# A change to a kernel

A Trainium2 kernel in raw Bass. Each change is traced through the code before it is run; then its result is given, and at the end why.

## The inputs

From the reference program:

~~~python
kernel_name = 'mk_xattn_ffn_d2_seqx_r8_d050d2'
~~~

The reference program's inputs, by name, type and shape:

~~~text
x: float32 [16, 128, 128]
ctx_1024: float32 [16, 128, 128]
fside_BxSx4_0: float32 [16, 128, 4]
L0_xattn_Wq: float32 [1024, 128]
L0_xattn_bq: float32 [1024]
L0_xattn_Wk: float32 [1024, 128]
L0_xattn_bk: float32 [1024]
L0_xattn_Wv: float32 [1024, 128]
L0_xattn_bv: float32 [1024]
L0_xattn_Wo: float32 [128, 1024]
L0_xattn_bo: float32 [128]
L0_xattn_Wg: float32 [16, 8]
L0_xattn_bg: float32 [16]
L0_ffn_w1: float32 [512, 128]
L0_ffn_b1: float32 [512]
L0_ffn_w2: float32 [128, 512]
L0_ffn_b2: float32 [128]
L1_xattn_igate_kernel: float32 [384, 8]
L1_xattn_igate_bias: float32 [8]
L1_xattn_fgate_kernel: float32 [384, 8]
L1_xattn_fgate_bias: float32 [8]
L1_ffn_router_w: float32 [128, 16]
L1_ffn_gate_w: float32 [16, 128, 64]
L1_ffn_up_w: float32 [16, 128, 64]
L1_ffn_down_w: float32 [16, 64, 128]
L1_ffn_shared_gate_w: float32 [128, 128]
L1_ffn_shared_up_w: float32 [128, 128]
L1_ffn_shared_down_w: float32 [128, 128]
~~~

## The kernel

This version passes the check below. Parts that the changes do not touch are left out, as marked.

~~~python
from contextlib import ExitStack
import math
import concourse.bass as bass
from concourse import mybir
F32 = mybir.dt.float32
BF16 = mybir.dt.bfloat16
F16 = mybir.dt.float16
ALU = mybir.AluOpType
ACT = mybir.ActivationFunctionType
AX = mybir.AxisListType
P = 128
B = 16
# ... lines 13 to 24 left out
H1 = 8
HW1 = P // H1
GH1 = H1 // 2
STACK = 3 * HW1
# ... lines 29 to 43 left out
def after(eng, sem, value):
    if isinstance(value, int) and value <= 0:
        return
    eng.wait_ge(sem, value)
class Order:
    def __init__(self, sem):
        self.eng, self.sem, self.n = None, sem, 0
    def on(self, eng):
        self.eng = eng
        return self
    def add(self, ins):
        self.n += 1
        ins.then_inc(self.sem, 1)
    def sync(self):
        self.eng.wait_ge(self.sem, self.n)
# ... lines 59 to 61 left out
def over_batches(eng, slots):
    for b in range(2):
        slots(b, b, 0)
    for half in range(2):
        with eng.Fori(0, 3) as i:
# ... lines 67 to 72 left out
def build(nc, T, out, stage):
    ctx = ExitStack()
    with ctx:
        def sb(name, shape, dt=F32, where=ctx):
            return where.enter_context(nc.sbuf_tensor(name, shape, dt))
        x_sb = sb("x_sb", [P, B, P])
        ctx_sb = sb("ctx_sb", [P, B, P])
        ctxT2 = sb("ctxT2", [P, 2, B, P], F16)
        ident = sb("ident", [P, P])
        identb = sb("identb", [P, P], BF16)
        bnst = sb("bnst", [P, B, 6])
        mv = sb("mv", [P, B, 2])
        rstd = sb("rstd", [P, B])
        steps = dict(dve=Order(ctx.enter_context(nc.semaphore("dve_order"))),
                     pool=Order(ctx.enter_context(nc.semaphore("pool_order"))),
                     asked=ctx.enter_context(nc.semaphore("sqrt_asked")),
                     shift=sb("ln_shift", [P, B]),
                     shift_ready=ctx.enter_context(nc.semaphore("ln_shift_ready")),
                     dve_xn=ctx.enter_context(nc.semaphore("dve_xn")),
# ... lines 92 to 94 left out
        later = dict(
# ... lines 96 to 105 left out
            moe_w2=sb("moe_w2", [P, 3, 2, NC, P], F16),
            rw2=sb("rw2", [P, 2, E1], F16),
            rowmax=sb("rowmax", [P, B, 1]),
            gk=sb("gk", [P, 3, 2, H1]),
            gb=sb("gb", [P, 2, H1]),
# ... lines 111 to 116 left out
            q_ready=ctx.enter_context(nc.semaphore("ffn_q_ready")),
        )
        for_attention = ExitStack()
        with for_attention:
            attention_phases(nc, T, sb, for_attention, x_sb, ctx_sb, ctxT2, ident, identb, bnst, mv, rstd,
                             later, steps)
        for name, shape, dt in (("order_i", [P, E1], mybir.dt.int32), ("desc", [P, E1], F32),
                                ("coefT", [P, B, P], BF16), ("spread", [P, EC, 2, FX], BF16)):
            later[name] = sb(name, shape, dt)
        with ExitStack() as for_mlstm:
            ahead = dict(
# ... lines 128 to 139 stand in the diff
                                ahead)
        if stage >= 4:
            with ExitStack() as scope:
                moe_phase(nc, sb, scope, x_sb, ident, identb, bnst, mv, rstd, steps, later, out)
        else:
            s_out = ctx.enter_context(nc.semaphore("s_out"))
            with nc.Block() as block:
                @block.sync
                def _(sp):
                    sp.dma_start(out.rearrange("b s d -> s b d"), x_sb[:]).then_inc(s_out, 16)
                    sp.wait_ge(s_out, 16)
def attention_phases(nc, T, sb, scope, x_sb, ctx_sb, ctxT2, ident, identb, bnst, mv, rstd, later, steps):
    buf = dict(
        xT2=sb("xT2", [P, 2, B, P], F16, scope),
        wT2=sb("wT2", [P, 3, 2, CH, P], F16, scope),
        woT=sb("woT", [P, CH, P], F32, scope),
        kron2=sb("kron2", [P, 2, H0, GN], F16, scope),
        spin=sb("spin", [P, B, P], F16, scope),
        spun=sb("spun", [P, 2, H0, P], F16, scope),
# ... lines 159 to 168 left out
        emb2=sb("emb2", [P, 2, 2, NG, P], F16, scope),
        vx2=sb("vx2", [P, 2, 2, H0, DK + 1], F16, scope),
    )
    with ExitStack() as prep:
        prepare_phase(nc, T, sb, prep, x_sb, ctx_sb, ctxT2, ident, identb, bnst, mv, rstd, steps, **buf)
    with ExitStack() as loop:
        attention_loop(nc, T, sb, loop, x_sb, ctxT2, identb, ident, bnst, mv, later, steps, **buf)
def prepare_phase(nc, T, sb, scope, x_sb, ctx_sb, ctxT2, ident, identb, bnst, mv, rstd, steps,
# ... lines 177 to 184 left out
    place = sb("place", [P, B, 4], F32, scope)
# ... lines 186 to 210 left out
    spin_hi = sb("spin_hi", [P, 2 * P], F16, scope)
    spin2 = sb("spin2", [P, 2 * P], F16, scope)
# ... lines 213 to 217 left out
    mix_hi = sb("mix_hi", [P, H0, TERMS], F16, scope)
    mix2 = sb("mix2", [P, H0, TERMS], F16, scope)
    mixer = sb("mixer", [P, H0, HALF, TERMS], F16, scope)
    spun_hi = sb("spun_hi", [P, 4, 4 * P], F16, scope)
# ... lines 222 to 227 left out
        sem(n) for n in ("x_in", "ctx_in", "wo_in", "box_in", "wgh_in", "bias_in"))
# ... lines 229 to 231 left out
        sem(n) for n in ("lnshift_ready", "xn_dve", "xn_act", "xn_pool"))
    boxes_ready, repeat_ready, kinds_ready, beta_psum, beta_ready, picked_psum, picked_read, sizes_ready = (
        sem(n) for n in ("boxes_ready", "repeat_ready", "kinds_ready", "beta_psum", "beta_ready", "picked_psum", "picked_read", "sizes_ready"))
    tr_psum, hi_ready, lo_ready, wo_ready = sem("tr_psum"), sem("hi_ready"), sem("lo_ready"), sem("wo_ready")
    dist_ready, square_ready, clip_ready, log_ready, frac_ready, wave_ready, emb_hi, bias_psum, biasT_ready, bo_psum = (
        sem(n) for n in ("dist_ready", "square_ready", "clip_ready", "log_ready", "frac_ready", "wave_ready",
                         "emb_hi", "bias_psum", "biasT_ready", "bo_psum"))
    phase_ready, sizes_psum, angle_ready, rounds_ready, spin_ready, spin_floor, spin_hi_ready, spin2_ready = (
        sem(n) for n in ("phase_ready", "sizes_psum", "angle_ready", "rounds_ready", "spin_ready", "spin_floor",
                         "spin_hi_ready", "spin2_ready"))
    wider_ready, wider_psum, mix_read, mix2_ready, mixer_ready, spun_psum, spun_hi_ready, spun_ready, wgp_ready = (
        sem(n) for n in ("wider_ready", "wider_psum", "mix_read", "mix2_ready", "mixer_ready", "spun_psum",
                         "spun_hi_ready", "spun_ready", "wgp_ready"))
    XN_ACT, XN_POOL = 1, 1
    XN_DVE = 4 - XN_ACT - XN_POOL
    def halves(n):
        if n < 4:
            return ctxT2[:, 0, 4 * n:4 * n + 4], ctxT2[:, 1, 4 * n:4 * n + 4], 1.0
# ... lines 250 to 261 left out
    def columns_of_places():
        return place[:, :, 0:2].unsqueeze(3).to_broadcast([P, B, 2, GN])
    def spun_bank(c):
        return psB[:, c % 4].rearrange("p (j h) m -> p j (h m)", j=2)
    with nc.Block() as block:
        @block.sync
        def _(sp):
            sp.dma_start(box[:], T["fside_BxSx4_0"].rearrange("b s c -> s b c")).then_inc(box_in, 16)
            sp.dma_start(x_sb[:], T["x"].rearrange("b s d -> s b d")).then_inc(x_in, 16)
            sp.dma_start(ctx_sb[:], T["ctx_1024"].rearrange("b s d -> s b d")).then_inc(ctx_in, 16)
            for k, name in enumerate(("L0_xattn_Wq", "L0_xattn_Wk", "L0_xattn_Wv")):
                sp.dma_start(raw[:, k], T[name].rearrange("(c p) d -> p c d", p=P)).then_inc(w_in[k], 16)
            sp.dma_start(raw[:, 3], T["L0_xattn_Wo"].rearrange("p (c d) -> p c d", d=P)).then_inc(wo_in, 16)
        @block.scalar
        def _(act):
            act.dma_start(wgh[:, 0:8], T["L0_xattn_Wg"]).then_inc(wgh_in, 16)
            with nc.allow_non_contiguous_dma(reason="16 words of bg, once"):
                act.dma_start(wgh[:, 8:9], T["L0_xattn_bg"].rearrange("(h o) -> h o", o=1)).then_inc(wgh_in, 16)
            nc.scalar.preload_act_table(ACT.Ln)
            act.wait_ge(boxes_ready, 1)
            nc.scalar.copy(half_of_kinds(0), columns_of_places()).then_inc(kinds_ready, 1)
            def beta_out(t):
                act.wait_ge(beta_psum, t + 1)
                nc.scalar.copy(beta[:, 4 * t:4 * t + 4], psB[:, t]).then_inc(beta_ready, 1)
# ... lines 286 to 296 left out
            def evacuate(n):
                act.wait_ge(tr_psum, n + 1)
                hi, _, up = halves(n)
# ... lines 300 to 304 left out
            def spun_high(c):
# ... lines 306 to 308 left out
                nc.scalar.copy(spun_hi[:, c % 4], psB[:, c % 4].rearrange("p a m -> p (a m)")
# ... lines 310 to 313 left out
            nc.scalar.activation(rstd[:], rstd[:], ACT.Sqrt).then_inc(steps["given"], 1)
# ... lines 315 to 324 left out
            for t in range(4):
                b = 4 * t + 3
                nc.scalar.activation(xn[:, b], x_sb[:, b], ACT.Identity, bias=lnshift[:, b:b + 1],
                                     scale=rstd[:, b:b + 1]).then_inc(xn_act, 1)
# ... lines 329 to 335 left out
            nc.scalar.copy(spin_hi[:], angle[:]).then_inc(spin_hi_ready, 1)
            nc.scalar.preload_act_table(ACT.Exp)
            act.wait_ge(wave_ready, 1)
            nc.scalar.copy(emb2[:, 0, 0], wave[:, 0]).then_inc(emb_hi, 1)
# ... lines 340 to 346 left out
        def _(pool):
# ... lines 348 to 374 left out
            for t in range(4):
                b = 4 * t + 2
                g.tensor_scalar(xn[:, b], x_sb[:, b], mv[:, b, 0:1], rstd[:, b:b + 1],
                                ALU.subtract, ALU.mult).then_inc(xn_pool, 1)
# ... lines 379 to 390 left out
        def _(dve):
# ... lines 392 to 463 left out
            v.tensor_scalar(rstd[:], mv[:, :, 1], LN_EPS, None, ALU.add).then_inc(steps["asked"], 1)
# ... lines 465 to 481 left out
            def low_half(n):
                dve.wait_ge(hi_ready, n + 1)
                hi, lo, up = halves(n)
                v.scalar_tensor_tensor(out=lo, in0=psT[:, n % 3], scalar=up, in1=hi, op0=ALU.mult,
                                       op1=ALU.subtract).then_inc(lo_ready, 1)
# ... lines 487 to 504 left out
            v.scalar_tensor_tensor(out=rounds[:], in0=rounds[:], scalar=ROUND, in1=turned[:], op0=ALU.subtract,
                                   op1=ALU.subtract).then_inc(rounds_ready, 1)
# ... lines 507 to 511 left out
            v.scalar_tensor_tensor(out=flat(whole[:].rearrange("p b g m -> p (b g) m")),
                                   in0=flat(whole[:].rearrange("p b g m -> p (b g) m")), scalar=ROUND,
                                   in1=flat(turns[:].rearrange("p b g m -> p (b g) m")), op0=ALU.subtract,
                                   op1=ALU.subtract).then_inc(frac_ready, 1)
            for t in range(4):
                for b in range(4 * t, 4 * t + XN_DVE):
                    v.tensor_scalar(xn[:, b], x_sb[:, b], mv[:, b, 0:1], rstd[:, b:b + 1],
                                    ALU.subtract, ALU.mult).then_inc(xn_dve, 1)
# ... lines 520 to 540 left out
        def _(pe):
# ... lines 542 to 565 left out
            nc.tensor.transpose(wgp_psum, wgk[:].rearrange("h k n -> h (k n)"),
                                ident[0:H0, 0:H0]).then_inc(wider_psum, 1)
# ... lines 568 to 589 left out
            nc.tensor.transpose(psA[:, 3, 0:3 * CH], biases[:], ident[0:3 * CH, 0:3 * CH]).then_inc(bias_psum, 1)
# ... lines 591 to 624 left out
def attention_loop(nc, T, sb, scope, x_sb, ctxT2, identb, ident, bnst, mv, later, steps,
# ... lines 626 to 645 left out
    qp_psum, q_ready, kp_psum, k_ready, vp_psum, vhi_ready, v_ready = (
        sem(n) for n in ("qp_psum", "q_ready", "kp_psum", "k_ready", "vp_psum", "vhi_ready", "v_ready"))
    max_psum, negmax_ready, score_psum, prob_ready, geo_psum, gprob_ready, gphi_ready, gplo_ready = (
        sem(n) for n in ("max_psum", "negmax_ready", "score_psum", "prob_ready", "geo_psum", "gprob_ready",
                         "gphi_ready", "gplo_ready"))
    pv_psum, rsum_ready, att_ready, attT_psum, attT_ready, op_psum, x1_ready, stat_ready = (
        sem(n) for n in ("pv_psum", "rsum_ready", "att_ready", "attT_psum", "attT_ready", "op_psum",
                         "x1_ready", "stat_ready"))
    dist_ready, square_ready, clip_ready, log_ready, turns_ready, whole_ready, frac_ready = (
        sem(n) for n in ("geo_dist_ready", "geo_square_ready", "geo_clip_ready", "geo_log_ready", "geo_turns_ready", "geo_whole_ready",
                         "geo_frac_ready"))
# ... lines 657 to 671 left out
    with nc.Block() as block:
        @block.sync
        def _(sp):
            ffn_in, moe_in, moe_w = later["ffn_in"], later["moe_in"], later["moe_w"]
            sp.dma_start(later["w1"][:], T["L0_ffn_w1"].rearrange("(c p) d -> p c d", p=P)).then_inc(ffn_in, 16)
            sp.dma_start(later["w2"][:], T["L0_ffn_w2"].rearrange("p (c d) -> p c d", d=P)).then_inc(ffn_in, 16)
            with nc.allow_non_contiguous_dma(reason="640 words of biases, once"):
                sp.dma_start(later["b1"][:], T["L0_ffn_b1"].rearrange("(c p) -> p c", p=P)).then_inc(ffn_in, 16)
                sp.dma_start(later["b2"][:], T["L0_ffn_b2"].rearrange("(p o) -> p o", o=1)).then_inc(ffn_in, 16)
            sp.dma_start(later["rw"][:], T["L1_ffn_router_w"]).then_inc(moe_in, 16)
            for k, name in enumerate(("gate", "up")):
                sp.dma_start(moe_w[:, k, 0:EC].rearrange("p c (two f) -> p (c two) f", two=2),
                             T[f"L1_ffn_{name}_w"].rearrange("e p f -> p e f")).then_inc(moe_in, 16)
                sp.dma_start(moe_w[:, k, EC], T[f"L1_ffn_shared_{name}_w"]).then_inc(moe_in, 16)
            sp.dma_start(moe_w[:, 2, 0:EC], T["L1_ffn_down_w"].rearrange("e f d -> (e f) d")
                         .rearrange("(c p) d -> p c d", p=P)).then_inc(moe_in, 16)
            sp.dma_start(moe_w[:, 2, EC], T["L1_ffn_shared_down_w"]).then_inc(moe_in, 16)
        @block.gpsimd
        def _(pool):
# ... lines 691 to 693 left out
            def low_emb(g, par):
                pool.wait_ge(emb_hi, g)
                gated()
                nc.gpsimd.tensor_tensor(emb2[:, par, 1], wave[:, par], emb2[:, par, 0],
                                        ALU.subtract).then_inc(emb_lo_odd if par else emb_lo_even, 2)
            def low_gprob(b, u):
                pool.wait_ge(gphi_ready, UN * b + u + 1)
                gated()
                nc.gpsimd.tensor_tensor(gprob2[:, u % 2, 1], gprob[:, u % 2], gprob2[:, u % 2, 0],
                                        ALU.subtract).then_inc(gplo_ready, 1)
# ... lines 704 to 865 left out
        def _(act):
# ... lines 867 to 872 left out
            def v_hi(b, par, half):
                act.wait_ge(vp_psum, 2 * b + half + 1)
                after(act, pv_psum, UN * (b - 1))
                nc.scalar.copy(vx2[:, par, 0, 8 * half:8 * half + 8, 0:DK],
                               aux[half][:].rearrange("p a m -> p (a m)").rearrange("p (h e) -> p h e", e=DK)
                               ).then_inc(vhi_ready, 1)
            def attT_out(b, half, frm):
                act.wait_ge(attT_psum, 2 * b + half + 1)
                after(act, op_psum, b)
                nc.scalar.copy(attT[:, 4 * half:4 * half + 4], aux[frm][:]).then_inc(attT_ready, 1)
            def gprob_hi(b, u):
                act.wait_ge(gprob_ready, UN * b + u + 1)
                after(act, pv_psum, UN * b + u - 1)
                nc.scalar.copy(gprob2[:, u % 2, 0], gprob[:, u % 2]).then_inc(gphi_ready, 1)
# ... lines 887 to 900 left out
            def high_emb(g, par):
                after(act, wave_ready, g - 1)
                after(act, geo_psum, UN * (g - 1))
                nc.scalar.copy(emb2[:, par, 0], wave[:, par]).then_inc(emb_hi, 1)
# ... lines 905 to 954 left out
        def _(dve):
# ... lines 956 to 980 left out
            def v_lo(b, par, half):
                dve.wait_ge(vhi_ready, 2 * b + half + 1)
                v.tensor_tensor(vx2[:, par, 1, 8 * half:8 * half + 8, 0:DK],
                                aux[half][:].rearrange("p a m -> p (a m)").rearrange("p (h e) -> p h e", e=DK),
                                vx2[:, par, 0, 8 * half:8 * half + 8, 0:DK], ALU.subtract).then_inc(v_ready, 1)
            def residual(b):
                dve.wait_ge(op_psum, b + 1)
                dve.wait_ge(x_biased, 4)
                v.tensor_tensor(x_sb[:, b], x_sb[:, b], aux[0][:, 0], ALU.add).then_inc(x1_ready, 1)
                dve.wait_ge(x1_ready, b + 1)
                v.bn_stats(bnst[:, b], x_sb[:, b]).then_inc(stat_ready, 1)
                v.tensor_reduce(later["rowmax"][:, b], x_sb[:, b], AX.X, ALU.max).then_inc(max_ready, 1)
            def distance(g, par):
                after(dve, turns_ready, g - 3)
                after(dve, whole_ready, g - 3)
                for n in range(NG):
                    ins = v.tensor_scalar(arg[:, par, n], beta[:, g], alpha[:, g, n:n + 1], gamma[:, g, n:n + 1],
                                          ALU.subtract, ALU.mult)
# ... lines 999 to 1008 left out
            def fraction(g, par):
                dve.wait_ge(whole_ready, g - 1)
                dve.wait_ge(turns_ready, g - 1)
                v.scalar_tensor_tensor(out=flat(whole[:, par]), in0=flat(whole[:, par]), scalar=ROUND,
                                       in1=flat(turns[:, par]), op0=ALU.subtract,
                                       op1=ALU.subtract).then_inc(frac_ready, 1)
# ... lines 1015 to 1066 left out
            aggregate(v, steps["dve"].on(dve), mv, bnst, range(B - 1))
            residual(B - 1)
def quantise_weights(nc, dve, order, later, stage):
# ... lines 1070 to 1082 left out
    if stage == 2:
        order.sync()
        for w in (w1, w2):
            order.add(v.tensor_scalar(w[:], w[:], ROUND, -128.0, ALU.subtract, ALU.max))
# ... lines 1087 to 1097 left out
def aggregate(v, order, mv, bnst, rows):
    for b in rows:
        order.add(v.bn_aggr(mv[:, b], bnst[:, b]))
def layernorm_all(v, steps, count, order, dve, first, bnst, mv, rstd, eps=LN_EPS):
    aggregate(v, order, mv, bnst, range(first, B))
    order.sync()
    v.tensor_scalar(rstd[:], mv[:, :, 1], eps, None, ALU.add).then_inc(steps["asked"], 1)
    dve.wait_ge(steps["given"], count)
    order.then(v.reciprocal(rstd[:], rstd[:]))
    v.scalar_tensor_tensor(out=steps["shift"][:], in0=mv[:, :, 0], scalar=-1.0, in1=rstd[:], op0=ALU.mult,
                           op1=ALU.mult).then_inc(steps["shift_ready"], 1)
ACT_XN = 1
def dve_normalises(v, steps, t, xn, x_sb, mv, rstd):
    for b in range(4 * t, 4 * t + 4 - ACT_XN):
        v.tensor_scalar(xn[:, b], x_sb[:, b], mv[:, b, 0:1], rstd[:, b:b + 1],
                        ALU.subtract, ALU.mult).then_inc(steps["dve_xn"], 1)
def act_normalises(nc, act, steps, phase, xn, x_sb, rstd):
    act.wait_ge(steps["shift_ready"], phase)
    for b in range(B):
        if b % 4 >= 4 - ACT_XN:
            nc.scalar.activation(xn[:, b], x_sb[:, b], ACT.Identity, bias=steps["shift"][:, b:b + 1],
                                 scale=rstd[:, b:b + 1]).then_inc(steps["act_xn"], 1)
def wait_normalised(pe, steps, phase, t):
# ... lines 1121 to 1133 stand in the diff
    def sem(name):
        return scope.enter_context(nc.semaphore(name))
    q1, q2, b1, b2, ws, q_ready = (later[k] for k in ("q1", "q2", "b1", "b2", "ws", "q_ready"))
    q1T = sb("q1T", [P, FC, P], BF16, scope)
    q2T = sb("q2T", [P, FC, P], BF16, scope)
    sc1 = sb("sc1", [P, FC], F32, scope)
# ... lines 1140 to 1159 left out
        sem(n) for n in ("ffn_top_ready", "ffn_top_psum", "ffn_inv_ready", "ffn_qT_psum", "ffn_qT_ready",
                         "ffn_back_psum"))
    xT_psum, xf_ready, xq_ready, h_psum, hid_ready, sc1_ready = (
        sem(n) for n in ("ffn_xT_psum", "ffn_xf_ready", "ffn_xq_ready", "ffn_h_psum", "ffn_hid_ready",
                         "ffn_sc1_ready"))
    hr_ready, hq_ready, y_psum, sc2_ready, y_done = (
        sem(n) for n in ("ffn_hr_ready", "ffn_hq_ready", "ffn_y_psum", "ffn_sc2_ready", "ffn_y_done"))
    with nc.Block() as block:
        @block.sync
        def _(sp):
            gk, gb, w_in = later["gk"], later["gb"], later["gate_in"]
            for k, name in enumerate(("L1_xattn_igate", "L1_xattn_fgate")):
                with nc.allow_non_contiguous_dma(reason="small gate weights, once"):
                    sp.dma_start(gk[:, :, k], T[name + "_kernel"].rearrange("(s p) h -> p s h", p=P)).then_inc(w_in, 16)
                sp.dma_start(gb[:, k], T[name + "_bias"].rearrange("(o h) -> o h", o=1)
                             .to_broadcast([P, H1])).then_inc(w_in, 16)
            for place, part in enumerate((0, 0, 1)):
                stack_part(sp, ahead["kS"], ctxT2, place, part, ahead["kS_in"])
        @block.gpsimd
        def _(pool):
            order = steps["pool"].on(pool)
            pool.wait_ge(xq_ready, NT)
            nc.gpsimd.memset(ahead["rowW"][:], -1.0).then_inc(ahead["rows_set"], 1)
            nc.gpsimd.memset(ahead["rowX"][:], 1.0).then_inc(ahead["rows_set"], 1)
        @block.scalar
        def _(act):
            act.wait_ge(steps["asked"], 2)
            nc.scalar.activation(rstd[:], rstd[:], ACT.Sqrt).then_inc(steps["given"], 1)
            act.wait_ge(qT_psum, 1)
            nc.scalar.copy(q1T[:], psW[:, :, 0:P]).then_inc(qT_ready, 1)
            act_normalises(nc, act, steps, 1, xn, x_sb, rstd)
            act.wait_ge(qT_psum, 2)
            nc.scalar.copy(q2T[:], psW[:, :, 0:P]).then_inc(qT_ready, 1)
# ... lines 1193 to 1212 left out
            for t in range(NT):
                act.wait_ge(y_psum, t + 1)
                if t >= 2:
                    act.wait_ge(back_psum, t - 1)
                nc.scalar.activation(xf[:, t % 2], psY[t % 2][:], ACT.Identity, bias=sc2[:, 1:2],
                                     scale=sc2[:, 0:1]).then_inc(y_ready, 1)
# ... lines 1219 to 1224 stand in the diff
            order = steps["dve"].on(dve)
            def scales(k):
                dve.wait_ge(top_psum, k + 1)
                order.then(v.tensor_reduce(topall[:, k:k + 1], psR[:], AX.X, ALU.max))
                order.then(v.tensor_scalar(step[:, k:k + 1], topall[:, k:k + 1], Q_EPS, 1.0 / 255.0,
                                           ALU.max, ALU.mult))
# ... lines 1231 to 1233 left out
            layernorm_all(v, steps, 2, order, dve, B - 1, bnst, mv, rstd)
            rowmax = later["rowmax"][:].rearrange("p b o -> p (b o)")
            order.then(v.tensor_tensor(rowmax, rowmax, mv[:, :, 0], ALU.subtract))
            order.then(v.tensor_tensor(rowmax, rowmax, rstd[:], ALU.mult))
            v.tensor_reduce(top[:, 0:1], rowmax, AX.X, ALU.max).then_inc(top_ready, 1)
            for t in range(NT):
                dve_normalises(v, steps, t, xn, x_sb, mv, rstd)
                if t == 0:
                    scales(0)
            def quant_bias(bias, sc, rc):
# ... lines 1244 to 1246 left out
                order.then(v.tensor_scalar(bias, bias, ROUND, None, ALU.subtract))
                order.then(v.tensor_tensor(bias, bias, sc, ALU.mult))
            for t in range(NT):
                dve.wait_ge(xf_ready, t + 1)
                order.then(v.tensor_scalar(xf[:, t % 2], xf[:, t % 2], 255.0, ROUND, ALU.min, ALU.add))
                v.tensor_scalar(xq[:, TG * t:TG * t + TG].rearrange("p b d -> p (b d)"), xf[:, t % 2], ROUND,
                                None, ALU.subtract).then_inc(xq_ready, 1)
# ... lines 1254 to 1266 left out
            def whole(t):
                order.sync()
                dve.wait_ge(hr_ready, sum(BY_ACT[:t + 1]))
                v.tensor_scalar(hq[:, t], hid[:, t], ROUND, 255.0, ALU.subtract, ALU.min).then_inc(hq_ready, 1)
            def residual(t):
                dve.wait_ge(back_psum, t + 1)
                xs = x_sb[:, TG * t:TG * t + TG]
                v.tensor_tensor(xs, xs, psT[t % 2][:], ALU.add).then_inc(y_done, 1)
            def statistics(t):
                dve.wait_ge(y_done, t + 1)
                for b in range(TG * t, TG * t + TG):
                    order.add(v.bn_stats(bnst[:, b], x_sb[:, b]))
# ... lines 1279 to 1292 left out
            aggregate(v, order, mv, bnst, range(B - TG))
            statistics(NT - 1)
        @block.tensor
        def _(pe):
            mm_ = nc.tensor.matmul
            def widest(k):
                pe.wait_ge(top_ready, k + 1)
                mm_(psR[:], top[:, k:k + 1].to_broadcast([P, P]), ident[:], start=True,
                    stop=True).then_inc(top_psum, 1)
            for k, q in enumerate((q1, q2)):
# ... lines 1303 to 1305 left out
                for c in range(FC):
                    mm = nc.tensor.transpose(psW[:, c, 0:P], q[:, c], identb[:])
# ... lines 1308 to 1310 left out
            for t in range(NT):
# ... lines 1312 to 1314 left out
                for j in range(TG):
                    mm = nc.tensor.transpose(psT[t % 2][:, j], xn[:, TG * t + j], ident[:])
# ... lines 1317 to 1334 left out
            def turn_back(t):
# ... lines 1336 to 1338 left out
                for j in range(TG):
                    mm = nc.tensor.transpose(psT[t % 2][:, j], xf[:, t % 2, j * P:(j + 1) * P], ident[:])
# ... lines 1341 to 1346 left out
def mlstm_phase(nc, T, sb, scope, x_sb, ctx_sb, ctxT2, ident, identb, bnst, mv, rstd, steps, later, ahead):
    G = 2
    GH = H1 // G
    VW = HW1 + 1
# ... lines 1351 to 1356 left out
    qT2 = sb("qT2", [P, 2, B, P], F16, scope)
    gk, gb = later["gk"], later["gb"]
    gk2 = sb("gk2", [P, 2, 3, 2 * H1], F16, scope)
    gates = sb("gates", [P, 2, 2, 2, GH1, HALF], F32, scope)
    gb_turned = sb("gb_turned", [P, 2, H1], F32, scope)
# ... lines 1362 to 1366 left out
    gain = sb("gain", [P, P], F32, scope)
    peak = sb("peak", [P, P], F32, scope)
    guard = sb("guard", [P, P], F32, scope)
    peak3 = sb("peak3", [P, NSPLIT, P], BF16, scope)
    gain3 = sb("gain3", [P, NSPLIT, P], BF16, scope)
    gain_left = sb("gain_left", [P, P], F32, scope)
# ... lines 1373 to 1380 stand in the diff
    num = sb("num", [P, B, H1, VW], F32, scope)
    square = sb("square", [P, 2, H1, HW1], F32, scope)
    msq = sb("msq", [P, B, H1], F32, scope)
    factor = sb("factor", [P, B, H1], F32, scope)
    tmp = sb("tmp3", [P, B, H1], F32, scope)
    qS_in, qS_lo_in = sem("ml_qS_in"), sem("ml_qS_lo_in")
    peak_in, gain_in = sem("ml_peak_in"), sem("ml_gain_in")
    def place(b):
# ... lines 1389 to 1391 left out
    with ExitStack() as prep, nc.Block() as block:
        psT = [prep.enter_context(nc.psum_tensor(f"psMT{i}", [P, 4, P], F32)) for i in range(2)]
        psI = prep.enter_context(nc.psum_tensor("psMI", [P, B, 2, 2, GH1], F32))
        psF = prep.enter_context(nc.psum_tensor("psMF", [P, 2, P], F32))
        psE = prep.enter_context(nc.psum_tensor("psME", [P, P], F32))
        parts_ready, gain_parts = sem("ml_parts_ready"), sem("ml_gain_parts")
# ... lines 1398 to 1411 stand in the diff
                sp.dma_start(rows_of(rowX, part), peak3[:, part]).then_inc(peak_in, 16)
        @block.gpsimd
        def _(pool):
            order = steps["pool"].on(pool)
            g = nc.gpsimd
            order.add(g.memset(future[:], MASKED))
            order.add(g.memset(v2[:, 0, :, :, HW1:], 1.0))
            order.add(g.memset(v2[:, 1, :, :, HW1:], 0.0))
# ... lines 1420 to 1428 stand in the diff
            order.then(g.tensor_copy(gain3[:, 1], gain_left[:]))
            order.then(g.tensor_tensor(gain_left[:], gain_left[:], gain3[:, 1], ALU.subtract))
            g.tensor_copy(gain3[:, 2], gain_left[:]).then_inc(gain_parts, 1)
        @block.scalar
        def _(act):
            act.wait_ge(steps["asked"], 3)
            nc.scalar.activation(rstd[:], rstd[:], ACT.Sqrt).then_inc(steps["given"], 1)
            nc.scalar.preload_act_table(ACT.Exp)
            act_normalises(nc, act, steps, 2, xn, x_sb, rstd)
# ... lines 1438 to 1447 stand in the diff
            nc.scalar.activation(soft[:], soft[:], ACT.Ln, bias=1.0).then_inc(soft_ready, 1)
            nc.scalar.preload_act_table(ACT.Exp)
            act.wait_ge(guard_psum, 1)
            nc.scalar.activation(eguard[:].rearrange("p s r j c -> p (s r j c)"), psE[:], ACT.Exp,
                                 scale=-1.0).then_inc(eg_ready, 1)
            act.wait_ge(ahead["rows_set"], 2)
            act.wait_ge(gain_parts, 1)
            for part in range(NSPLIT):
                act.dma_start(rows_of(rowW, NSPLIT + part), gain3[:, part]).then_inc(gain_in, 16)
        @block.vector
        def _(dve):
# ... lines 1459 to 1463 left out
            v.scalar_tensor_tensor(out=gk2[:, 1], in0=flat_gk, scalar=W_UP, in1=gk2[:, 0], op0=ALU.mult,
                                   op1=ALU.subtract).then_inc(gk_ready, 1)
            order.then(v.tensor_copy(gb_turned[:].rearrange("p k (r j) -> p k r j", r=2),
                                     gb[:].rearrange("p k (j r) -> p k r j", r=2)))
            layernorm_all(v, steps, 3, order, dve, B - 4, bnst, mv, rstd)
            for t in range(4):
                dve_normalises(v, steps, t, xn, x_sb, mv, rstd)
            order.add(v.memset(zeros[:], 0.0))
            order.add(v.memset(ones[:], 1.0))
            for t in range(4):
                dve.wait_ge(qhi_ready, t + 1)
                v.tensor_tensor(qT2[:, 1, 4 * t:4 * t + 4], psT[t % 2][:], qT2[:, 0, 4 * t:4 * t + 4],
                                ALU.subtract).then_inc(qlo_ready, 1)
            dve.wait_ge(gate_psum, 1)
            for k in range(2):
                for odd in range(2):
                    v.scalar_tensor_tensor(out=gates[:, k, odd].rearrange("p r j c -> p c (r j)"),
                                           in0=psI[:, HALF * odd:HALF * odd + HALF, k].rearrange("p c r j -> p c (r j)"),
                                           scalar=1.0 / W_UP, in1=gb_turned[:, k].unsqueeze(1).to_broadcast([P, HALF, H1]),
# ... lines 1483 to 1485 left out
            v.scalar_tensor_tensor(out=soft[:], in0=low[:], scalar=-2.0, in1=psF[:, 1], op0=ALU.mult,
                                   op1=ALU.add).then_inc(abs_ready, 1)
            dve.wait_ge(soft_ready, 2)
            order.then(v.tensor_tensor(low[:], low[:], soft[:], ALU.subtract))
            order.then(v.tensor_tensor_scan(csum[:], ones[:], low[:], 0.0, ALU.mult, ALU.add))
            v.tensor_tensor(gain[:], psF[:, 0], csum[:], ALU.subtract).then_inc(gain_ready, 1)
            dve.wait_ge(gain_ready, 1)
            order.then(v.tensor_tensor_scan(peak[:], zeros[:], gain[:], MASKED, ALU.add, ALU.max))
            v.tensor_tensor(guard[:], csum[:], peak[:], ALU.add).then_inc(guard_ready, 1)
            dve.wait_ge(guard_ready, 1)
            for part in range(NSPLIT):
                v.tensor_copy(peak3[:, part], peak[:]).then_inc(parts_ready, 1)
                dve.wait_ge(parts_ready, part + 1)
                if part < NSPLIT - 1:
                    order.then(v.tensor_tensor(peak[:], peak[:], peak3[:, part], ALU.subtract))
        @block.tensor
        def _(pe):
            mm_ = nc.tensor.matmul
            def gate_products(b, s, src):
                for x_part, w_part in PARTS:
                    mm = mm_(psI[:, place(b)], src[:, x_part, b],
# ... lines 1507 to 1511 left out
            for b in range(B):
                for s in (1, 2):
                    gate_products(b, s, ctxT2)
            for t in range(4):
                wait_normalised(pe, steps, 2, t)
                if t >= 2:
                    pe.wait_ge(qlo_ready, t - 1)
                for j in range(4):
                    mm = nc.tensor.transpose(psT[t % 2][:, j], xn[:, 4 * t + j], ident[:])
                mm.then_inc(qT_psum, 1)
            pe.wait_ge(qlo_ready, 4)
            for b in range(B):
                mm = gate_products(b, 0, qT2)
            mm.then_inc(gate_psum, 1)
            pe.wait_ge(gates_ready, 4)
            for k in range(2):
                mm = nc.tensor.transpose(psF[:, k], gates[:, k].rearrange("p s r j c -> p (s r j c)"), ident[:])
            mm.then_inc(gatesT_psum, 1)
            pe.wait_ge(guard_ready, 1)
            nc.tensor.transpose(psE[:], guard[:], ident[:]).then_inc(guard_psum, 1)
    with ExitStack() as loop, nc.Block() as block:
        psA = [loop.enter_context(nc.psum_tensor(f"psMA{i}", [P, GH, P], F32)) for i in range(RING)]
        psS = [loop.enter_context(nc.psum_tensor(f"psMS{i}", [P, GH, P], F32)) for i in range(RING)]
        psN = [loop.enter_context(nc.psum_tensor(f"psMN{i}", [P, H1, VW], F32)) for i in range(2)]
        s_psum, a_psum, d_ready, c_ready, chi_ready, clo_ready, n_psum, n_ready = (
            sem(n) for n in ("ml_s_psum", "ml_a_psum", "ml_d_ready", "ml_c_ready", "ml_chi_ready", "ml_clo_ready",
                             "ml_n_psum", "ml_n_ready"))
        sq_ready, ms_ready, x_ready, y_ready = (sem(n) for n in ("ml_sq_ready", "ml_ms_ready", "ml_x_ready",
                                                                 "ml_y_ready"))
        def flat(a):
            return a.rearrange("p j n -> p (j n)")
        @block.gpsimd
# ... lines 1544 to 1549 stand in the diff
                    order.add(nc.gpsimd.iota(order_i[:], pattern=[[-1, E1]], base=E1, channel_multiplier=0))
                    order.add(nc.gpsimd.memset(spread[:], 0.0))
                if b == made_at[1]:
                    order.add(nc.gpsimd.memset(later["coefT"][:], 0.0))
                    order.sync()
                    nc.gpsimd.tensor_copy(later["desc"][:], order_i[:]).then_inc(later["moe_const"], 1)
                if b in made_at[2:]:
                    part = made_at.index(b) - 2
                    order.then(nc.gpsimd.affine_select(out=spread[:], in_=spread[:], compare_op=ALU.not_equal,
                                                       fill=1.0, base=-E1 * part,
# ... lines 1560 to 1562 left out
            for b in range(B):
                for g in range(G):
                    pool.wait_ge(chi_ready, G * b + g + 1)
                    nc.gpsimd.tensor_tensor(cmat2[:, b % 3, 1, g], cmat[:, b % 2, g], cmat2[:, b % 3, 0, g],
                                            ALU.subtract).then_inc(clo_ready, 1)
                routing_constants(b)
            for t in range(4):
                bs = slice(4 * t, 4 * t + 4)
                pool.wait_ge(y_ready, t + 1)
                nc.gpsimd.tensor_tensor(x_sb[:, bs], x_sb[:, bs], xn[:, bs], ALU.add).then_inc(x_ready, 1)
        @block.tensor
        def _(pe):
            mm_ = nc.tensor.matmul
            def exponents(b):
                for g in range(G):
                    n = G * b + g
                    after(pe, d_ready, n - RING + 1)
                    mm_(psA[n % RING][:], identb[:], future[:].unsqueeze(1).to_broadcast([P, GH, P]), start=True,
# ... lines 1581 to 1584 left out
                for j in range(GH):
                    for g in range(G):
                        at = 32 * (2 * (b % 2) + g)
                        mm = mm_(psA[(G * b + g) % RING][:, j], rowW[at:at + 2 * NSPLIT, j, b // 2],
                                 rowX[at:at + 2 * NSPLIT, j, b // 2], start=False, stop=(j == GH - 1),
                                 skip_group_check=True)
                        if j == GH - 1:
                            mm.then_inc(a_psum, 1)
            def scores(b):
                after(pe, c_ready, G * b + 1 - RING + 1)
                for j in range(GH):
                    for g in range(G):
                        at = 64 * g
                        mm = mm_(psS[(G * b + g) % RING][:, j], kS[at:at + STACK, j, b], qS[at:at + STACK, j, b],
                                 start=True, stop=True)
                        if j == GH - 1:
                            mm.then_inc(s_psum, 1)
            def values(b):
                pe.wait_ge(clo_ready, G * b + G)
                after(pe, n_ready, b - 1)
                for h in range(H1):
                    for c_part, v_part in PARTS:
                        mm = mm_(psN[b % 2][:, h], cmat2[:, b % 3, c_part, h % 2, h // 2], v2[:, v_part, b, h],
                                 start=(h == 0 and c_part + v_part == 0), stop=(h == H1 - 1 and c_part == 1),
                                 skip_group_check=True)
                mm.then_inc(n_psum, 1)
            pe.wait_ge(qS_in, 16 * 4 * GH)
            pe.wait_ge(qS_lo_in, 16 * 2 * GH)
            pe.wait_ge(ahead["kS_in"], 16 * 6 * GH)
# ... lines 1614 to 1621 left out
        def _(act):
# ... lines 1623 to 1628 left out
            def high(b, g):
                act.wait_ge(c_ready, G * b + g + 1)
                after(act, n_psum, b - 2)
                nc.scalar.copy(cmat2[:, b % 3, 0, g], cmat[:, b % 2, g]).then_inc(chi_ready, 1)
            def sums(b):
                act.wait_ge(n_psum, b + 1)
                nc.scalar.copy(num[:, b], psN[b % 2][:]).then_inc(n_ready, 1)
# ... lines 1636 to 1646 left out
        def _(dve):
            v = nc.vector
            def weigh(b, g):
# ... lines 1650 to 1653 left out
                v.scalar_tensor_tensor(out=flat(cmat[:, b % 2, g]), in0=flat(psS[n % RING][:]), scalar=HW1 ** -0.5,
                                       in1=flat(decay[:, g]), op0=ALU.mult, op1=ALU.mult).then_inc(c_ready, 1)
            def squares(b):
# ... lines 1657 to 1659 left out
                v.tensor_tensor(square[:, par], num[:, b, :, 0:HW1], num[:, b, :, 0:HW1],
# ... lines 1661 to 1664 left out
            def low_weights(n):
                raw, hi, lo = expert_halves(later)[n]
                dve.wait_ge(later["moe_hi"], n + 1)
                v.scalar_tensor_tensor(out=lo, in0=raw, scalar=W_UP, in1=hi, op0=ALU.mult,
                                       op1=ALU.subtract).then_inc(later["moe_lo"], 1)
# ... lines 1670 to 1684 left out
            total = num[:, :, :, HW1]
# ... lines 1686 to 1695 left out
            v.tensor_scalar(tmp[:], tmp[:], 1.0 / HW1, 1e-6, ALU.mult, ALU.add).then_inc(steps["asked"], 1)
# ... lines 1697 to 1699 left out
            def statistics(t):
                dve.wait_ge(x_ready, t + 1)
                for b in range(4 * t, 4 * t + 4):
                    order.add(v.bn_stats(bnst[:, b], x_sb[:, b]))
            for t in range(4):
                bs = slice(4 * t, 4 * t + 4)
                v.tensor_tensor(xn[:, bs].rearrange("p b (h e) -> p b h e", h=H1), num[:, bs, :, 0:HW1],
                                factor[:, bs].unsqueeze(3).to_broadcast([P, 4, H1, HW1]),
# ... lines 1708 to 1711 left out
            aggregate(v, order, mv, bnst, range(B - 4))
            statistics(3)
def moe_phase(nc, sb, scope, x_sb, ident, identb, bnst, mv, rstd, steps, later, out):
# ... lines 1715 to 1728 left out
    xT2 = sb("xTe2", [P, 2, B, P], F16, scope)
# ... lines 1730 to 1738 left out
    inter2 = sb("inter2", [P, RING, 2, TG * P], F16, scope)
# ... lines 1740 to 1749 left out
        sem(n) for n in ("moe_xT_psum", "moe_xhi_ready", "moe_xlo_ready", "moe_r_psum",
                         "moe_shifted", "moe_exp_ready"))
# ... lines 1752 to 1754 left out
        sem(n) for n in ("moe_gu_psum", "moe_g_ready", "moe_prod_ready", "moe_c_psum", "moe_inter_ready",
                         "moe_hi_ready", "moe_lo_ready", "moe_down_done", "moe_y_ready", "moe_stored"))
# ... lines 1757 to 1764 left out
    with nc.Block() as block:
        @block.sync
        def _(sp):
            for t in range(NT):
                sp.wait_ge(y_ready, t + 1)
                sp.dma_start(out[TG * t:TG * t + TG].rearrange("b s d -> s b d"),
                             x_sb[:, TG * t:TG * t + TG]).then_inc(stored, 16)
            sp.wait_ge(stored, 16 * NT)
        @block.gpsimd
        def _(pool):
# ... lines 1775 to 1777 left out
            def shared_low(t):
                pool.wait_ge(sh_hi, t + 1)
                nc.gpsimd.tensor_tensor(sh_inter2[:, t, 1], sh_inter[:, t], sh_inter2[:, t, 0],
                                        ALU.subtract).then_inc(sh_lo, 1)
            def low(n):
                ring = n % RING
                pool.wait_ge(hi_ready, n + 1)
                nc.gpsimd.tensor_tensor(inter2[:, ring, 1], inter[:, ring], inter2[:, ring, 0],
                                        ALU.subtract).then_inc(lo_ready, 1)
# ... lines 1787 to 1797 left out
        def _(act):
            act.wait_ge(steps["asked"], 5)
            nc.scalar.activation(rstd[:], rstd[:], ACT.Sqrt).then_inc(steps["given"], 1)
            nc.scalar.preload_act_table(ACT.Exp)
            act_normalises(nc, act, steps, 3, xn, x_sb, rstd)
            for t in range(NT):
                act.wait_ge(xT_psum, t + 1)
                nc.scalar.copy(xT2[:, 0, TG * t:TG * t + TG], turned(t)).then_inc(xhi_ready, 1)
# ... lines 1806 to 1808 left out
            def shared(t):
                act.wait_ge(gu_psum, t + 1)
                nc.scalar.activation(sh_g[:, t], psG[t % BANKS][:], ACT.Silu, scale=1.0 / W_UP)
                nc.scalar.copy(sh_u[:, t], psU[t % BANKS][:]).then_inc(sh_read, 1)
            def shared_high(t):
                act.wait_ge(sh_made, t + 1)
                nc.scalar.copy(sh_inter2[:, t, 0], sh_inter[:, t]).then_inc(sh_hi, 1)
            def coefT_out(t):
                act.wait_ge(coef_psum, t + 1)
                nc.scalar.copy(flat(coefT[0:K3, TG * t:TG * t + TG]), coef_bank(t)).then_inc(coefT_ready, 1)
# ... lines 1819 to 1823 left out
            def high(n):
# ... lines 1825 to 1827 left out
                nc.scalar.copy(inter2[:, n % RING, 0], inter[:, n % RING]).then_inc(hi_ready, 1)
# ... lines 1829 to 1847 left out
        def _(dve):
# ... lines 1849 to 1853 left out
            for t in range(NT):
                dve.wait_ge(xhi_ready, t + 1)
                v.tensor_tensor(xT2[:, 1, TG * t:TG * t + TG], turned(t), xT2[:, 0, TG * t:TG * t + TG],
                                ALU.subtract).then_inc(xlo_ready, 1)
# ... lines 1858 to 2012 left out
~~~

## The check

Each version is built for the chip and then run in the instruction-level simulator with its race detector on. The run must end, and the outputs must be finite and agree with the reference within bounds. A version can fail by a data race, a semaphore race, a deadlock, NaN or inf, wrong values, a read of memory that it has not written, or a refusal by the build. The simulator fills memory that was never written with NaN and refuses most reads of bytes that still belong to an earlier tile.

## Change 1, to the kernel above

~~~diff
--- before.py
+++ after.py
@@ -128,12 +128,14 @@
                 kS=sb("kS", [P, GH1, B, P], F16, for_mlstm),
                 rowW=sb("rowW", [P, GH1, HALF, P], BF16, for_mlstm),
                 rowX=sb("rowX", [P, GH1, HALF, P], BF16, for_mlstm),
+                v2=sb("v2", [P, 2, B, H1, HW1 + 1], F16, for_mlstm),
                 kS_in=for_mlstm.enter_context(nc.semaphore("ml_kS_in")),
                 rows_set=for_mlstm.enter_context(nc.semaphore("ml_rows_set")),
             )
             if stage >= 2:
                 with ExitStack() as scope:
-                    ffn_phase(nc, T, sb, scope, x_sb, ctxT2, ident, identb, bnst, mv, rstd, steps, later, ahead)
+                    ffn_phase(nc, T, sb, scope, x_sb, ctx_sb, ctxT2, ident, identb, bnst, mv, rstd, steps, later,
+                              ahead)
             if stage >= 3:
                 with ExitStack() as scope:
                     mlstm_phase(nc, T, sb, scope, x_sb, ctx_sb, ctxT2, ident, identb, bnst, mv, rstd, steps, later,
@@ -1121,13 +1123,13 @@
     groups = B // 4 * (phase - 1) + t + 1
     pe.wait_ge(steps["dve_xn"], (4 - ACT_XN) * groups)
     pe.wait_ge(steps["act_xn"], ACT_XN * groups)
-def stack_part(eng, dest, halves, place, part, sem):
-    for c in range(GH1):
+def stack_part(eng, dest, halves, place, part, sem, chunks=range(GH1)):
+    for c in chunks:
         for a in range(2):
             row = HW1 * (2 * c + a)
             at = 64 * a + HW1 * place
             eng.dma_start(dest[at:at + HW1, c], halves[row:row + HW1, part]).then_inc(sem, 16)
-def ffn_phase(nc, T, sb, scope, x_sb, ctxT2, ident, identb, bnst, mv, rstd, steps, later, ahead):
+def ffn_phase(nc, T, sb, scope, x_sb, ctx_sb, ctxT2, ident, identb, bnst, mv, rstd, steps, later, ahead):
     TG = 4
     NT = B // TG
     BY_ACT = (2, 2, 2, FC)
@@ -1219,6 +1221,7 @@
             act.wait_ge(later["moe_in"], 16 * 7)
             for raw, hi, _ in expert_halves(later):
                 nc.scalar.activation(hi, raw, ACT.Copy, scale=W_UP).then_inc(later["moe_hi"], 1)
+            nc.scalar.copy(ahead["v2"][:, 0, :, :, 0:HW1], ctx_sb[:].rearrange("p b (h e) -> p b h e", h=H1))
         @block.vector
         def _(dve):
             v = nc.vector
@@ -1373,8 +1376,7 @@
     eguard = sb("eguard", [P, 2, 2, GH1, HALF], F32, scope)
     future = sb("future", [P, P], BF16, scope)
     qS = sb("qS", [P, GH, B, P], F16, scope)
-    kS, rowW, rowX = ahead["kS"], ahead["rowW"], ahead["rowX"]
-    v2 = sb("v2", [P, 2, B, H1, VW], F16, scope)
+    kS, rowW, rowX, v2 = ahead["kS"], ahead["rowW"], ahead["rowX"], ahead["v2"]
     decay = sb("decay", [P, G, GH, P], F32, scope)
     cmat = sb("cmat", [P, 2, G, GH, P], F32, scope)
     cmat2 = sb("cmat2", [P, 3, 2, G, GH, P], F16, scope)
@@ -1398,14 +1400,14 @@
         qT_psum, qhi_ready, qlo_ready, gk_ready, gate_psum, gates_ready, gatesT_psum = (
             sem(n) for n in ("ml_qT_psum", "ml_qhi_ready", "ml_qlo_ready", "ml_gk_ready", "ml_gate_psum",
                              "ml_gates_ready", "ml_gatesT_psum"))
-        abs_ready, soft_ready, gain_ready, guard_ready, guard_psum, eg_ready, vhi_ready = (
+        abs_ready, soft_ready, gain_ready, guard_ready, guard_psum, eg_ready = (
             sem(n) for n in ("ml_abs_ready", "ml_soft_ready", "ml_gain_ready", "ml_guard_ready",
-                             "ml_guard_psum", "ml_eg_ready", "ml_vhi_ready"))
+                             "ml_guard_psum", "ml_eg_ready"))
         @block.sync
         def _(sp):
             sp.wait_ge(qhi_ready, 4)
             stack_part(sp, qS, qT2, 0, 0, qS_in)
-            stack_part(sp, qS, qT2, 2, 0, qS_in)
+            stack_part(sp, qS, qT2, 2, 0, qS_in, range(0, GH - 2))
             sp.wait_ge(parts_ready, NSPLIT)
             sp.wait_ge(ahead["rows_set"], 2)
             for part in range(NSPLIT):
@@ -1420,9 +1422,8 @@
             order.sync()
             order.add(g.affine_select(out=future[:], in_=future[:], compare_op=ALU.is_gt, fill=0.0,
                                       base=0, pattern=[[-1, P]], channel_multiplier=1))
-            pool.wait_ge(vhi_ready, 1)
-            order.add(g.tensor_tensor(v2[:, 1, :, :, 0:HW1], ctx_sb[:].rearrange("p b (h e) -> p b h e", h=H1),
-                                      v2[:, 0, :, :, 0:HW1], ALU.subtract))
+            pool.wait_ge(qlo_ready, 4)
+            stack_part(pool, qS, qT2, 1, 1, qS_lo_in)
             pool.wait_ge(gain_ready, 1)
             order.then(g.tensor_copy(gain3[:, 0], gain[:]))
             order.then(g.tensor_tensor(gain_left[:], gain[:], gain3[:, 0], ALU.subtract))
@@ -1438,10 +1439,7 @@
             for t in range(4):
                 act.wait_ge(qT_psum, t + 1)
                 nc.scalar.copy(qT2[:, 0, 4 * t:4 * t + 4], psT[t % 2][:]).then_inc(qhi_ready, 1)
-            nc.scalar.copy(v2[:, 0, :, :, 0:HW1],
-                           ctx_sb[:].rearrange("p b (h e) -> p b h e", h=H1)).then_inc(vhi_ready, 1)
-            act.wait_ge(qlo_ready, 4)
-            stack_part(act, qS, qT2, 1, 1, qS_lo_in)
+            stack_part(act, qS, qT2, 2, 0, qS_in, range(GH - 2, GH))
             act.wait_ge(abs_ready, 1)
             nc.scalar.activation(soft[:], soft[:], ACT.Exp, scale=-1.0).then_inc(soft_ready, 1)
             act.wait_ge(soft_ready, 1)
@@ -1544,6 +1542,8 @@
         def _(pool):
             order = steps["pool"].on(pool)
             made_at = (2, 4, 6, 8, 10)
+            order.add(nc.gpsimd.tensor_tensor(v2[:, 1, :, :, 0:HW1], ctx_sb[:].rearrange("p b (h e) -> p b h e", h=H1),
+                                              v2[:, 0, :, :, 0:HW1], ALU.subtract))
             def routing_constants(b):
                 spread, order_i = later["spread"], later["order_i"]
                 if b == made_at[0]:
~~~

### Trace

1. The diff, hunk by hunk.
   - `build`: `v2` [P, 2, B, H1, HW1 + 1] F16 becomes an `ahead` tensor in `for_mlstm`; `ffn_phase` gains `ctx_sb`.
   - `stack_part`: a `chunks` argument, default `range(GH1)`.
   - `ffn_phase` ACT: a final copy of `ctx_sb` into `v2[:, 0, :, :, 0:HW1]`, with no increment.
   - `mlstm_phase`: the local `v2` goes and the name is taken from `ahead`.
   - First mLSTM block: semaphore `vhi_ready` goes. SP issues place 2 for chunks `range(0, GH - 2)` only.
   - Pool, first block: the `vhi_ready` wait and the `v2` low subtract go; a wait `qlo_ready` 4 and `stack_part(pool, qS, qT2, 1, 1, qS_lo_in)` come in.
   - ACT, first block: the `v2` high copy, `act.wait_ge(qlo_ready, 4)` and the low stack go; `stack_part(act, qS, qT2, 2, 0, qS_in, range(GH - 2, GH))` comes in.
   - Second block, Pool: the `v2` low subtract comes first.

2. Space. `v2` takes 2·16·8·17·2 = 8704 bytes per partition. In the mLSTM phase it was already present, so that sum is unchanged. The FFN phase grows by 8704 bytes; its total cannot be formed, since many allocations are left out. The mLSTM scope prints `qS` 16 KiB, `qT2` 8 KiB, `cmat` 8 KiB, `cmat2` 12 KiB, `decay` 4 KiB and `num` 8704 bytes, all absent during the FFN, so nothing printed points to an overflow.

3. `v2` high. Who writes it before its first read? The FFN ACT stream writes columns 0:16 of part 0, after `moe_in` 16·7. The SP load issues 1 + 2·(1 + 1) + 2 = 7 DMAs on that semaphore, so that wait can be met. Source is fp32 SBUF, destination fp16 SBUF, legal for ACT. The readers sit two blocks later. Does a Block's end order them? The kernel leans on it elsewhere: FFN's last `statistics(NT - 1)` adds `bn_stats` with no sync, and the next block's `aggregate` reads `bnst`. The Pool memsets of column 16 (`HW1:`) touch other bytes. No printed line writes `ctx_sb` after its load in `prepare_phase`.

4. `v2` low in the second block. Pool reads `ctx_sb` and `v2[:, 0]`, writes `v2[:, 1, :, :, 0:HW1]`; all SBUF, legal for Pool. PE reads it in `values(b)` after `pe.wait_ge(clo_ready, G * b + G)`, which is 2 for b = 0. The two increments come from later Pool subtracts. Does the first of them imply the `v2` subtract is done? The Trainium skill's GPSIMD page says each Q7 core takes its share of instruction N+1 as it finishes its share of N, and an instruction completes only when all eight are done. Completion of the later one therefore implies every core's share of the earlier one. The subtract increments `pool_order` through `order.add`, so later `order.sync()` counts stay consistent.

5. `qS` counts. GH = 8 // 2 = 4, GH1 = 4. SP place 0: 4 chunks × 2 = 8 DMAs. SP place 2, chunks 0 and 1: 4 DMAs. ACT place 2, chunks 2 and 3: 4 DMAs. Sum 16 × 16 = 256, and PE waits `16 * 4 * GH` = 256. The wait needs every increment, so two issuing queues cannot satisfy it early. Pool low: 8 DMAs, 128 = `16 * 2 * GH`. Destination rows are 64a + 16·place, so places 0, 1 and 2 are disjoint in each half, and the chunks are disjoint too.

6. Pool's low stack. It reads `qT2[:, 1]`, written by DVE with `.then_inc(qlo_ready, 1)` four times; `pool.wait_ge(qlo_ready, 4)` precedes it. That read is ordered. No cycle arises: DVE reaches `qlo_ready` 4 from `qhi_ready` and PE transposes, neither of which awaits Pool's later work.

7. ACT's new stack. It reads `halves[row:row + HW1, part]` with part 0, that is `qT2[row:row+16, 0]` over all 16 batches. For c = 2: rows 64..79 (a = 0) and 80..95 (a = 1); for c = 3: 96..111 and 112..127. The writer is the loop just before: `nc.scalar.copy(qT2[:, 0, 4 * t:4 * t + 4], psT[t % 2][:]).then_inc(qhi_ready, 1)` for t = 0..3, on ACT itself. Does anything on ACT between the t = 3 copy and the first `eng.dma_start` wait for that copy? The printed stream has none: SP's equivalent has `sp.wait_ge(qhi_ready, 4)`, while ACT goes straight from the loop into the DMAs.

8. Does queue order on ACT supply the order? The Trainium skill's PSUM page says that the sequencer only waits for earlier engine instructions to be dispatched, not to complete; the DMA page says the data are moved by the SDMA engines, and any wait must be done by the issuing sequencer. A DMA issued behind a copy is thus not ordered after its write. The deleted `act.wait_ge(qlo_ready, 4)` used to stand before ACT's DMAs and implied all four copies, since DVE waits `qhi_ready` t + 1 before each low half. It left with the block.

9. Which bytes are exposed? At t = 3 ACT waits `qT_psum` 4. PE's fourth transposes follow `pe.wait_ge(qlo_ready, 2)`, so copies t = 0 and 1 have landed. Copies t = 2 and t = 3 (batches 8..15) have no such chain. The DMA rows include batches 12..15 in partitions 64..127, exactly what copy t = 3 writes. Write by ACT, read by DMA, same SBUF bytes, no semaphore between them.

10. Could DMA latency hide it? A first-byte delay may let the values come out right, but the detector asks for an ordering, and none is printed. The accesses remain unordered on every schedule.

11. Weighing. Counts, `v2` ownership and the Pool reads close. The ACT stack over `qT2[:, 0]` does not: an ordering edge was lost and no printed line replaces it. Stale or unwritten batches would be a later symptom; the race report is expected first. FFN space is a lesser uncertainty. The forecast is a data race on `qT2`.

Verdict before the run: it fails with a data race (chance of passing: 7 in 100).

### Result

The version failed with a data race.

~~~text
RaceCondition: Single-core race (core 0)
READ(qT2) without proper synchronization with prior op WRITE(qT2) which is Activation instruction #491, but this READ is only synchronized with Activation instructions through #490. The current op is SDMA packets on HWDGE queue of Activation (qActDynamicHW) engines 0,1,2,3,4,5,6,7,8,9,10,11,12,13,14,15 (#2 on engine 0).
Prior Instruction I-5112 : ACT TensorCopy wait:S[ml_qT_psum]>=3 out=[dt.float16@qT2_set+1024:[[4096, 128], [1, 512]]] in=[dt.float32@psMT0_set:[[512, 128], [1, 512]]]  update:S[ml_qhi_ready]++1
Current Instruction I-5115 : ACT DMACopy out=[dt.float16@qS_set+266240:[[8192, 16], [1, 2048]]] in=[dt.float16@qT2_set+262144:[[4096, 16], [1, 2048]]] queue=qActDynamicHW mode=Copy oob_is_err=True cce_op=AluOpType.bypass single_packet=False ant_dge_precooked=False  update:S[ml_qS_in]+=16
~~~

## Trying a fix

Steps 7 to 9 found this: Activation #491, waiting `ml_qT_psum` >= 3, is copy t = 2 into `qT2`. The ACT DMA for c = 2, a = 0 reads from partition 64 (262144 = 64 × 4096), synchronized only through #490. ACT needs `qhi_ready` 4 before its stack.

~~~diff
--- before.py
+++ after.py
@@ -1440,4 +1440,5 @@
                 act.wait_ge(qT_psum, t + 1)
                 nc.scalar.copy(qT2[:, 0, 4 * t:4 * t + 4], psT[t % 2][:]).then_inc(qhi_ready, 1)
+            act.wait_ge(qhi_ready, 4)
             stack_part(act, qS, qT2, 2, 0, qS_in, range(GH - 2, GH))
             act.wait_ge(abs_ready, 1)
~~~

The four ACT copies each add 1 to `qhi_ready`, so a wait for 4 covers copies t = 2 and t = 3 before any of the ACT DMAs, as it does on SP. The copies need nothing later on ACT, so no cycle forms, and no DMA count changes. The failing run built, so space is settled. The remaining risk is a later race hidden by this one, in the moved `v2` work of the second block; its printed chains look closed. Chance of passing: 90 in 100.

The patched version passed the check.

The run confirms that `act.wait_ge(qhi_ready, 4)` cures the fault in the simulator; the patched version was not run on a chip. Each ACT DMA reads all 16 batches, so the wait for all four copies adds no more order than needed. The split of place 2 and every other hunk stay. What it gives up is issuing those DMAs while the last copies still run. The moved `v2` work passed only together with the rest.

## Why change 1 failed

The Trainium skill gives the rule: the sequencer waits for earlier engine instructions to be dispatched, not completed (PSUM page), and DMA engines do not wait on semaphores (DMA page). Before the change, ACT's DMAs read part 1 of `qT2`, which DVE writes, and `act.wait_ge(qlo_ready, 4)` ordered them after those writes. The same wait would have covered the new DMAs of part 0, because each low half follows its high copy. A chip could therefore stack stale `qT2` rows; that is not run.

The trace in hindsight. The forecast of a data race on `qT2` was right, and steps 7 to 9 decided it: the run bears out their boundary between copies t = 0 and 1, which are covered, and t = 2 and 3, which are not.

Step 2 gives `cmat2` its right size: it takes 3·2·2·4·128·2 = 12288 bytes per partition, which is 12 KiB. The step's conclusion about space does not depend on it, since `cmat2` is absent during the FFN.

Step 3 leaned on a weak example. It took `bnst` as evidence that a Block's end orders accesses, but `order.then(v.tensor_copy(gb_turned[:]` precedes `aggregate` on the same order, and the body of `then` is left out, so that example proves little.

The pass of the patched version settles, for the simulator, the space doubt of step 2 and the orderings of steps 3 to 6. It showed no second fault behind the first.

To carry over. When DMAs are issued from the queue of the engine that writes their source, check that a wait or an explicit drain before the first DMA that reads those bytes implies the completion of the writes. The wait may be on the writer's own semaphore or on one that is raised only after the writes; queue position does not supply the order.
